# A change to a kernel

A Trainium2 kernel in raw Bass. Each change is traced through the code before it is run; then its result is given, and at the end why.

## The inputs

From the reference program:

~~~python
kernel_name = 'mk_adaln_ffn_d4_seqx_r4_2518c5'
~~~

The reference program's inputs, by name, type and shape:

~~~text
x: float32 [4, 512, 512]
fside_BxSxS_0: float32 [4, 512, 512]
cond_512: float32 [4, 128]
L0_cond_w: float32 [512]
L0_cond_u: float32 [512]
L0_ffn_w1: float32 [2048, 512]
L0_ffn_b1: float32 [2048]
L0_ffn_ln_g: float32 [2048]
L0_ffn_ln_b: float32 [2048]
L0_ffn_w2: float32 [512, 2048]
L0_ffn_b2: float32 [512]
L1_cond_w: float32 [512]
L1_cond_u: float32 [512]
L1_ffn_w_up: float32 [1024, 512]
L1_ffn_w_down: float32 [512, 1024]
L2_cond_w: float32 [512]
L2_cond_u: float32 [512]
L2_ffn_W_gate: float32 [8, 512]
L2_ffn_w_gate_proj: float32 [8, 512, 256]
L2_ffn_w_up_proj: float32 [8, 512, 256]
L2_ffn_w_down_proj: float32 [8, 256, 512]
L3_cond_w: float32 [512]
L3_cond_u: float32 [512]
L3_ffn_SU_ug: float32 [512]
L3_ffn_SU_dp: float32 [2048]
L3_ffn_Wscale_ug: float32 [4096]
L3_ffn_Wscale_dp: float32 [512]
L3_ffn_W_up: float32 [2048, 512]
L3_ffn_W_gate: float32 [2048, 512]
L3_ffn_W_down: float32 [512, 2048]
~~~

## The kernel

This version passes the check below. Parts that the changes do not touch are left out, as marked.

~~~python
from contextlib import ExitStack
import concourse.bass as bass
from concourse import mybir
F32 = mybir.dt.float32
F32R = mybir.dt.float32r
BF16 = mybir.dt.bfloat16
F16 = mybir.dt.float16
U32 = mybir.dt.uint32
ALU = mybir.AluOpType
ACT = mybir.ActivationFunctionType
AXIS = mybir.AxisListType
ds = bass.ds
P = 128
LAYERS = 4
BATCH, TIME, CH = 4, 512, 512
TOK = BATCH * TIME
CT = CH // P
# ... lines 18 to 22 left out
EXPERTS, EXP_H = 8, 256
CHUNK = EXP_H
NCHUNK = 8
HT = CHUNK // P
GU = CT * CHUNK
DN = HT * CH
WCOLS = 2 * GU + DN
# ... lines 30 to 34 left out
ROUTE_COLS = sum(width for _, width in ROUTE_CONSTANTS)
# ... lines 36 to 47 left out
    def at(self, i):
        return self.sem, self.start + (i + 1) * self.step
# ... lines 50 to 80 left out
class Tables:
    def __init__(self, core, scope, c, d, bank):
        self.c, self.d, self.bank, self.events = c, d, bank, core.event
# ... lines 84 to 94 left out
    def cond_sum(self, eng):
        eng.wait_ge(*self.loaded.at(4))
        eng.wait_ge(*self.constants.at(0))
        eng.matmul(self.bank[:, 0:BATCH], self.c["ones"][:, :], self.cond[:, :], start=True, stop=True).then_inc(*self.tf_sum.inc)
    def functions(self, eng):
        eng.wait_ge(*self.constants.at(0))
        eng.wait_ge(*self.tf_sum.at(0))
        eng.activation(self.tf[:, :], self.bank[:, 0:BATCH], ACT.Sigmoid).then_inc(*self.tf_done.inc)
# ... lines 103 to 116 left out
    def of_units(self, eng):
        c = self.c
        eng.wait_ge(*self.loaded.at(4))
        eng.tensor_copy(c["H128"][:, :], self.h128[:, :])
# ... lines 121 to 145 left out
class WholeTransform:
    def __init__(self, core, scope, src, dst, h, bank, name):
        self.src, self.dst, self.h, self.bank = src, dst, h, bank
        self.a, self.out = (core.pair(scope, f"{name}_{n}", [P, CH], F32) for n in ("a", "out"))
# ... lines 150 to 155 left out
    def product(self, eng, i, p):
# ... lines 157 to 159 left out
        eng.matmul(self.bank[:, :], self.h[:, :], self.a[p][:, :], start=True, stop=True).then_inc(*self.multiplied.inc)
    def evacuate(self, eng, i, p):
# ... lines 162 to 164 left out
        eng.activation(self.out[p][:, :], self.bank[:, :], ACT.Copy).then_inc(*self.out_done.inc)
# ... lines 166 to 188 left out
class Wkv:
    def __init__(self, core, scope, c, d, out, layer, slots, gate=None, preloads=(), banks=(),
                 first=0, count=UNITS, tiles=None, added=()):
        self.preloads, self.layer, self.c, self.banks = preloads, layer, c, banks
        self.core, self.slots, self.gate, self.count = core, slots, gate, count
        of_units = lambda t: t[:, first * TIME:(first + count) * TIME]
        self.d, self.out = {k: of_units(d[k]) for k in ("fside", "ek", "ekv")}, of_units(out)
        of_layer = lambda t: t[:, layer * UNITS + first:layer * UNITS + first + count]
        self.tag = f"wkv{layer}_{first}_"
# ... lines 198 to 204 left out
        buf = lambda n: tiles(n) if tiles else [core.sb(scope, f"wkv{layer}_{n}{p}", [P, TIME], F32) for p in range(slots)]
        self.k, self.ek, self.eu, self.ekv = buf("k"), buf("ek"), buf("eu"), buf("ekv")
        self.fd, self.bd, self.fn, self.bn = buf("fd"), buf("bd"), buf("fn"), buf("bn")
    def E(self, name):
        return self.e.setdefault(name, self.core.event(self.tag + name))
# ... lines 210 to 322 left out
    def den_on_tensor(self, eng, i, p):
        bank = self.banks[0]
# ... lines 325 to 330 left out
        for t, part in enumerate(parts):
            last = eng.matmul(bank[:, :], self.c["ident"][:, :], part[p][:, :], start=t == 0, stop=part is parts[-1])
        last.then_inc(*self.E("den").inc)
    def num_on_tensor(self, eng, i, p):
        bank = self.banks[-1]
# ... lines 336 to 341 left out
        for t, part in enumerate((self.k, self.fn, self.bn)):
            last = eng.matmul(bank[:, :], self.c["ident"][:, :], part[p][:, :], start=t == 0, stop=t == 2)
# ... lines 344 to 374 left out
        eng.tensor_tensor(fd, fd, self.bd[p][:, :], ALU.add).then_inc(*self.E("both").inc)
# ... lines 376 to 398 left out
        eng.activation(r0, fd, ACT.Ln, bias=self.c["tiny"][:, :]).then_inc(*self.E("ln").inc)
# ... lines 400 to 405 left out
        eng.activation(r0, r0, ACT.Exp, scale=-1.0).then_inc(*self.E("recip").inc)
# ... lines 407 to 427 left out
    def stored(self, eng):
        for p in range(self.slots):
            eng.wait_ge(*self.sent[p].at((self.count - self.slots + p) // self.slots))
            if not self.layer:
                eng.wait_ge(*self.ek_sent[p].at((self.count - self.slots + p) // self.slots * 2 + 1))
def front(core, c, d, z_out, down_mid):
# ... lines 434 to 436 left out
    E = lambda n: e.setdefault(n, core.event(f"front_{n}"))
# ... lines 438 to 441 left out
    with ExitStack() as s:
# ... lines 443 to 465 left out
        def _(eng):
# ... lines 467 to 493 left out
        def _(eng):
# ... lines 495 to 514 left out
        def _(eng):
# ... lines 516 to 545 left out
        def _(eng):
# ... lines 547 to 590 left out
def layer0(core, c, d, z_in, wkv_out, tern):
    nc = core.nc
    e = {}
    def E(name):
        return e.setdefault(name, core.event(f"l0_{name}"))
# ... lines 596 to 604 left out
    with ExitStack() as s:
        pair = lambda n, w, dt=F32: core.pair(s, f"l0_{n}_", [P, w], dt)
        col = lambda n: core.pair(s, f"l0_{n}_", [P, 1], F32)
# ... lines 608 to 629 left out
        def _(eng):
# ... lines 631 to 660 left out
        def _(eng):
# ... lines 662 to 733 left out
        def _(eng):
# ... lines 735 to 812 left out
        def _(eng):
# ... lines 814 to 867 left out
        def _(eng):
# ... lines 869 to 964 left out
def layer1(core, c, d, ratio, wkv_out, down_mid, down_full, load_up):
    nc = core.nc
    e = {}
    def E(name):
        return e.setdefault(name, core.event(f"l1_{name}"))
# ... lines 970 to 972 left out
    with ExitStack() as s:
        pair = lambda n, w, dt=F32: core.pair(s, f"l1_{n}_", [P, w], dt)
        col = lambda n: core.pair(s, f"l1_{n}_", [P, 1], F32)
# ... lines 976 to 985 left out
        p_g = core.banks(s, "l1_pg", [P, FF1])
# ... lines 987 to 1001 left out
        def _(eng):
# ... lines 1003 to 1027 left out
        def _(eng):
# ... lines 1029 to 1054 left out
            def half_hadamard_h(i, p, m):
                for k in range(CT):
                    for t, part in enumerate((hh, hl)):
                        last = eng.matmul(p_g[:, m * 512:(m + 1) * 512], part[p][:, m * 512 + k * P:m * 512 + (k + 1) * P],
# ... lines 1059 to 1108 left out
        def _(eng):
# ... lines 1110 to 1135 left out
            def round2(i, p):
# ... lines 1137 to 1139 left out
                eng.activation(qm2[p][:, :], p_g[:, :], ACT.Identity, bias=c["pos_round16"][:, :],
# ... lines 1141 to 1187 left out
        def _(eng):
# ... lines 1189 to 1194 left out
        def _(eng):
# ... lines 1196 to 1249 left out
            def max2(i, p):
# ... lines 1251 to 1253 left out
                eng.tensor_reduce(m2[p][:, :], p_g[:, :], AXIS.X, ALU.max, apply_absolute_value=True).then_inc(*E("m2").inc)
# ... lines 1255 to 1261 left out
            hadamard_blocks(eng, H_built, H, c["H128"], 1)
# ... lines 1263 to 1309 left out
class LayerStart:
# ... lines 1311 to 1324 left out
    def load_weights(self, eng, i):
        eng.dma_start(self.raw[:, 0:2 * GU], self.d["gated"][ds(i * (P // BATCH), P), :]).then_inc(*self.w_in.inc)
        eng.dma_start(self.raw[:, 2 * GU:].rearrange("p (h n) -> p h n", h=HT),
# ... lines 1328 to 1331 left out
        self.core, self.c, self.d, self.ratio = core, c, d, ratio
# ... lines 1333 to 1344 left out
    def E(self, name):
        return self.e.setdefault(name, self.core.event(f"in3_{name}"))
# ... lines 1347 to 1364 left out
    def weigh_first(self, eng, i, raw_read, tiles=range(TPB)):
# ... lines 1366 to 1459 left out
def experts(core, c, d, ratio, ratio3, up_front, up_in, block, start):
    nc = core.nc
    e = {}
    def E(name, step=1):
        return e.setdefault(name, core.event(f"moe_{name}", step))
# ... lines 1465 to 1475 left out
    with ExitStack() as s:
# ... lines 1477 to 1481 left out
        columns_of, at = {}, 0
        for name, width in ROUTE_CONSTANTS:
            columns_of[name], at = consts[:, at:at + width], at + width
        before, number, index, lane = (columns_of[n] for n in ("before", "number", "index", "lane"))
# ... lines 1486 to 1492 left out
        of_batch_sum, mask = core.sb(s, "rt_of_batch", [P, EXPERTS], F32), [small(f"mask{p}_", 8) for p in range(2)]
# ... lines 1494 to 1499 left out
        count, ends, passed = (core.sb(s, f"rt_{n}", [P, EXPERTS], F32) for n in ("count", "ends", "passed"))
# ... lines 1501 to 1539 left out
        def _(eng):
# ... lines 1541 to 1601 left out
        def _(eng):
# ... lines 1603 to 1747 left out
        def _(eng):
# ... lines 1749 to 1861 left out
        def _(eng):
# ... lines 1863 to 1893 left out
        def _(eng):
# ... lines 1895 to 1944 left out
            def tables():
                link = lambda ins: links(eng, ins, links.n)
                eng.wait_ge(*E("counts").at(0))
                eng.tensor_tensor(count[:, :], p_count[:, 0:EXPERTS], first_slot[:, :], ALU.subtract).then_inc(*E("counted").inc)
                eng.wait_ge(*E("counted").at(0))
                link(eng.tensor_scalar(blocks, count[:, :], 1.0 / P, 0.49609375, ALU.mult, ALU.add))
# ... lines 1951 to 1993 left out
                if b + 2 < BATCH:
                    for n in range((b + 2) * CT + 2, (b + 3) * CT):
                        z(n)
            one_hot(BATCH - 1)
            tables()
            weights_apart()
            take_list()
            sources()
            for n in range(UNITS):
                x_plus_z(n)
            eng.wait_ge(*E("x_plus_z").at(UNITS - 1))
            w.set_ends(eng)
            for j in range(TURNS + 1):
                for u in unit(j, 1, 0):
                    w.newton(eng, u, u % w.slots)
                for n in block_of(j, 0, 0):
                    hidden(n)
                for u in unit(j, 1, 0):
                    w.quotient(eng, u, u % w.slots)
                for u in unit(j, 1, 1):
                    w.newton(eng, u, u % w.slots)
                for u in unit(j, 1, 1):
                    w.quotient(eng, u, u % w.slots)
                for u in unit(j, 0, 0):
                    w.scan_alone(eng, u, u % w.slots, "scan_d", False)
                for u in unit(j, 0, 0):
                    w.bound(eng, u, u % w.slots)
                for u in unit(j, 0, 0):
                    w.scan_alone(eng, u, u % w.slots, "scan_n", False)
                for n in block_of(j, 0, 1):
                    hidden(n)
                for u in unit(j, 0, 0):
                    w.scan_alone(eng, u, u % w.slots, "scan_d", True)
                for n in block_of(j, 0, 2):
                    hidden(n)
                for u in unit(j, 0, 0):
                    w.scan_alone(eng, u, u % w.slots, "scan_n", True)
                for u in unit(j, 0, 1):
                    w.bound(eng, u, u % w.slots)
                for u in unit(j, 0, 0):
                    w.both(eng, u, u % w.slots)
                for u in unit(j, 0, 1):
                    w.scan_alone(eng, u, u % w.slots, "scan_d", False)
                for u in unit(j, 0, 0):
                    w.den(eng, u, u % w.slots)
                for n in block_of(j, 0, 3):
                    hidden(n)
                for n in block_of(j, 0, 4):
                    hidden(n)
                for u in unit(j, 0, 1):
                    w.scan_alone(eng, u, u % w.slots, "scan_d", True)
                for u in unit(j, 0, 1):
                    w.scan_alone(eng, u, u % w.slots, "scan_n", False)
                for u in unit(j, 0, 1):
                    w.both(eng, u, u % w.slots)
                for u in unit(j, 0, 1):
                    w.den(eng, u, u % w.slots)
                for u in unit(j, 0, 1):
                    w.scan_alone(eng, u, u % w.slots, "scan_n", True)
    def over(eng, *what):
        for name in what:
            if name == "results":
                for p in range(OUTS):
                    eng.wait_ge(*out_sent[p].at((NB - 1 - p) // OUTS))
            elif name == "ratios":
                w.stored(eng)
            elif name == "sources":
                eng.wait_ge(*E("sources").at(0))
                for k in range(2):
                    eng.wait_ge(*E("weight").at(k))
            elif name in ("ratio", "newton"):
                eng.wait_ge(*w.E(name).at(UNITS - 1))
            else:
                eng.wait_ge(*E(name).at(NB - 1))
    return over
def gated_ffn(core, c, d, ratio, block, before, start):
    nc = core.nc
    e = {}
    def E(name, step=1):
        return e.setdefault(name, core.event(f"ffn3_{name}", step))
# ... lines 2074 to 2080 stand in the diff
        wl = core.pair(s, "ffn3_wl", [P, WCOLS], F32R)
        hf = start.h
        hh = [core.pair(s, f"ffn3_hh{t}_", [P, TIME], F32R) for t in range(HT)]
        hl = [core.pair(s, f"ffn3_hl{t}_", [P, TIME], F32R) for t in range(HT)]
        ws, su, out_s = start.ws, start.su, start.out_s
        gate_s = core.sb(s, "ffn3_gate_scale", [P, NCHUNK, BATCH], F32)
        up_s = core.sb(s, "ffn3_up_scale", [P, NCHUNK, BATCH], F32)
        gate_c = core.pair(s, "ffn3_gate_chunk", [P, HT], F32)
        p_g = [core.banks(s, f"ffn3_pg{t}", [P, TIME]) for t in range(HT)]
        p_u = [core.banks(s, f"ffn3_pu{t}", [P, TIME]) for t in range(HT)]
        p_o = core.banks(s, "ffn3_po", [P, CT, TIME])
        p_w = [p_g[0], p_u[0], p_g[1], p_u[1]]
        piece = lambda t, n: t[:, n * TIME:(n + 1) * TIME]
        inp = LayerInput(core, s, c, d, ratio, p_o, (wh[1], wl[1]), start)
        def chunk_w(parts, slot, which, k, o):
            at = {"gate": k * CHUNK, "up": GU + k * CHUNK, "down": 2 * GU + k * CH}[which] + o * P
            return parts[slot // BATCH][:, at:at + P]
        @block.sync
        def _(eng):
            def load(i, slot):
                if slot % BATCH:
                    return
                if i >= BATCH:
                    eng.wait_ge(*w_lo.at(i // BATCH - 1))
                if i == BATCH:
                    eng.wait_ge(*inp.E("cols_of_y").at(UNITS - 1))
                start.load_weights(eng, i)
            def send_out(i, slot):
                if i >= N - BATCH:
                    b = i - (N - BATCH)
                    for o in range(CT):
                        eng.wait_ge(*E("x").at(CT * i + o))
                        at = o * TOK + b * TIME
                        eng.dma_start(d["out"][:, at:at + TIME], c["x"][:, o, b * TIME:(b + 1) * TIME]).then_inc(*out_sent.inc)
            before(eng, "results", "sources")
            for j in range(N + 6):
                if j == 1:
                    before(eng, "ratios")
                for i in due(j, 0, BATCH):
                    inp.load_ratio(eng, i)
                for i in due(j, 0, N):
                    if i:
                        load(i, i % U)
                for i in due(j, BATCH + 1, N):
                    send_out(i, i % U)
            eng.wait_ge(*out_sent.at(CT * BATCH - 1))
        @block.scalar
        def _(eng):
            def high(i, slot):
                if slot % BATCH:
                    return
                eng.wait_ge(*w_in.at(i // BATCH))
                eng.wait_ge(*w2_in[slot // BATCH].at(i // U))
                if i >= U:
                    eng.wait_ge(*E("down").at(CT * (i - U + BATCH) - 1))
                elif i == BATCH:
                    eng.wait_ge(*inp.E("cols_of_y").at(UNITS - 1))
                eng.activation(wh[slot // BATCH][:, :], raw[:, :], ACT.Copy).then_inc(*w_hi.inc)
            def first_high():
                eng.wait_ge(*w_in.at(0))
                for n in range(PIECES):
                    eng.activation(piece(wh[0], n), piece(raw, n), ACT.Copy).then_inc(*E("first_hi").inc)
                eng.wait_ge(*w2_in[0].at(0))
                eng.activation(wh[0][:, 2 * GU:], raw[:, 2 * GU:], ACT.Copy).then_inc(*w_hi.inc)
            def high_turned(m, pieces):
                for n in pieces:
                    eng.wait_ge(*turned.at(PIECES * m + n))
                    eng.activation(piece(wh[m % 2], n), p_w[n][:, :], ACT.Copy).then_inc(*turned_hi.inc)
            def silu(i, slot, t):
                eng.wait_ge(*E(f"gate{t}").at(i))
                if i >= 1:
                    eng.wait_ge(*E(f"hh{t}").at(i - 1))
                    eng.wait_ge(*E(f"hl{t}").at(i - 1))
                if slot % BATCH == 0:
                    eng.wait_ge(*E("chunk_scale").at(i // BATCH))
                scale = gate_c[slot // BATCH][:, t:t + 1]
                eng.activation(hf[t], p_g[t][:, :], ACT.Silu, scale=scale).then_inc(*E(f"silu{t}").inc)
            def high_h(i, slot, t):
                eng.wait_ge(*E(f"h{t}").at(i))
                if i >= 2:
# ... lines 2161 to 2164 left out
            high_turned(0, range(PIECES))
            inp.weigh_first(eng, 0, w_lo)
            inp.gates(eng, 0)
            inp.z_high(eng, 0)
            inp.weigh_first(eng, 1, w_lo)
            def silus(i):
                for t in range(HT):
                    silu(i, i % U, t)
            def high_hs(i):
                for t in range(HT):
                    high_h(i, i % U, t)
            inp.weigh_both(eng, 2, (0, 1))
            inp.gates(eng, 1)
            silus(0)
            inp.weigh_both(eng, 2, (2, 3))
            inp.z_high(eng, 1)
            inp.weigh_both(eng, 3, (0, 1))
            inp.gates(eng, 2)
            high_hs(0)
            silus(1)
            inp.weigh_both(eng, 3, (2, 3))
            inp.z_high(eng, 2)
            inp.gates(eng, 3)
            high_hs(1)
            high(BATCH, BATCH)
            silus(2)
            inp.z_high(eng, 3)
            high_hs(2)
            silus(3)
            high_turned(1, range(PIECES - 1))
            high_hs(3)
            high_turned(1, range(PIECES - 1, PIECES))
            for i in range(BATCH, N):
                silus(i)
                high_hs(i)
                if i % BATCH == 1 and i + 3 < N:
                    high(i + 3, (i + 3) % U)
                if i % BATCH == 2 and i + 2 < N:
                    high_turned((i + 2) // BATCH, range(PIECES))
        @block.gpsimd
        def _(eng):
            def low(i, slot):
                if slot % BATCH:
                    return
                eng.wait_ge(*w_hi.at(i // BATCH))
                eng.tensor_tensor(wl[slot // BATCH][:, :], raw[:, :], wh[slot // BATCH][:, :].bitcast(F32),
                                  ALU.subtract).then_inc(*w_lo.inc)
            def low_h(i, slot):
                for t in range(HT):
                    eng.wait_ge(*E(f"hh{t}").at(i))
                    eng.tensor_tensor(hl[t][slot % 2][:, :], hf[t], hh[t][slot % 2][:, :].bitcast(F32),
                                      ALU.subtract).then_inc(*E(f"hl{t}").inc)
            before(eng, "results", "sources")
            for b in range(BATCH):
                inp.gather(eng, b)
            inp.add_both(eng, 2, range(TPB))
            inp.add_both(eng, 3, (0, 1))
            for i in range(N):
                low_h(i, i % U)
                if i == 0:
                    inp.add_both(eng, 3, (2, 3))
                if i == 1:
                    low(BATCH, BATCH)
                if i % BATCH == 1 and i > BATCH and i + 3 < N:
                    low(i + 3, (i + 3) % U)
        @block.tensor
        def _(eng):
            def product(i, slot, which, t):
                tok = slice(slot % BATCH * TIME, (slot % BATCH + 1) * TIME)
                ps, free, done = (p_g[t], f"silu{t}", f"gate{t}") if which == "gate" else (p_u[t], f"h{t}", f"up{t}")
                eng.wait_ge(*turned_lo.at(PIECES * (i // BATCH) + PIECES - 1))
                if i % BATCH == 3 and i >= BATCH and i + 1 < N:
                    eng.wait_ge(*turned_lo.at(PIECES * (i // BATCH + 1) + p_w.index(ps)))
                if i >= 1:
                    eng.wait_ge(*E(free).at(i - 1))
                n = 0
                for m, k in enumerate(AS_MADE):
                    if i < BATCH:
                        eng.wait_ge(*inp.E("z_low").at(CT * i + m))
                    for part, z in ((wh, inp.zhi), (wh, inp.zlo), (wl, inp.zhi)):
                        last = eng.matmul(ps[:, :], chunk_w(part, slot, which, k, t), z[:, k, tok],
# ... lines 2246 to 2254 stand in the diff
                    for m, k in enumerate(AS_MADE):
                        eng.wait_ge(*inp.E("z_high").at(CT * i + m))
                        for part in (wh, wl):
                            eng.matmul(p_g[t][:, :], chunk_w(part, i, "gate", k, t), inp.zhi[:, k, tok],
                                       start=(m == 0 and part is wh), stop=False)
                for t in range(HT):
                    for m, k in enumerate(AS_MADE):
                        eng.wait_ge(*inp.E("z_low").at(CT * i + m))
                        last = eng.matmul(p_g[t][:, :], chunk_w(wh, i, "gate", k, t), inp.zlo[:, k, tok],
                                          start=False, stop=(m == CT - 1))
                    last.then_inc(*E(f"gate{t}").inc)
            def gate_up(i, slot):
                for t in range(HT):
                    product(i, slot, "gate", t)
                    product(i, slot, "up", t)
            def down(i, slot):
                for t in range(HT):
                    eng.wait_ge(*E(f"hl{t}").at(i))
                eng.wait_ge(*w_lo.at(i // BATCH))
                for o in range(CT):
                    if i >= 1:
                        eng.wait_ge(*E("x").at(CT * (i - 1) + o))
                    n = 0
                    for k in range(HT):
                        for w, h in ((wh, hh), (wh, hl), (wl, hh)):
                            last = eng.matmul(p_o[:, o, :], chunk_w(w, slot, "down", k, o), h[k][slot % 2][:, :],
                                              start=(n == 0), stop=(n == 3 * HT - 1))
                            n += 1
                    last.then_inc(*E("down").inc)
            def turn_weights(m, i, pieces):
                if m:
                    eng.wait_ge(*w_lo.at(m))
                for n in pieces:
                    if not m:
                        eng.wait_ge(*E("first_lo").at(n))
                    if i is not None:
                        eng.wait_ge(*E(("silu", "h")[n % 2] + str(n // 2)).at(i))
                    for t, part in enumerate((wh, wl)):
                        last = eng.matmul(p_w[n][:, :], c["H128"][:, :], piece(part[m % 2], n), start=t == 0, stop=t == 1)
                    last.then_inc(*turned.inc)
            def next_cols(i):
                eng.wait_ge(*inp.E("x").at(CT * i - 1))
                inp.cols_of_y(eng, i)
            before(eng, "zc", "h", "hc", "eo")
            turn_weights(0, None, range(PIECES))
            inp.cols_of_y(eng, 0)
            for i in range(BATCH):
                gates_of_new(i)
                if i + 1 < BATCH:
                    next_cols(i + 1)
                for t in range(HT):
                    product(i, i, "up", t)
                if i == 2:
                    eng.wait_ge(*inp.E("x").at(UNITS - 1))
                    down(0, 0)
            turn_weights(1, 3, range(PIECES - 1))
            down(1, 1)
            turn_weights(1, 3, range(PIECES - 1, PIECES))
            down(2, 2)
            for i in range(BATCH, N + 1):
                if i < N:
                    gate_up(i, i % U)
                m = (i + 2) // BATCH if i % BATCH == 2 and i + 2 < N else None
                if m is not None:
                    turn_weights(m, i, range(PIECES - 1))
                down(i - 1, (i - 1) % U)
                if m is not None:
                    turn_weights(m, i, range(PIECES - 1, PIECES))
        @block.vector
        def _(eng):
            eng.wait_ge(*consts.at(3))
            def chunk_scale(i, slot):
                if i >= U:
                    eng.wait_ge(*E("silu1").at(i - U + BATCH - 1))
                eng.tensor_copy(gate_c[slot // BATCH][:, :], gate_s[:, :, :].rearrange("p b t -> p (b t)")[:, ds(i, HT)]).then_inc(*E("chunk_scale").inc)
            def hidden(i, slot, t):
                eng.wait_ge(*E(f"up{t}").at(i))
                eng.wait_ge(*E(f"silu{t}").at(i))
                if i >= 1:
                    eng.wait_ge(*E(f"hl{t}").at(i - 1))
# ... lines 2335 to 2338 left out
            def add(i, slot):
                tb = slot % BATCH
                x = c["x"][:, :, tb * TIME:(tb + 1) * TIME]
                for o in range(CT):
# ... lines 2343 to 2345 left out
                    eng.scalar_tensor_tensor(x[:, o, :], p_o[:, o, :], out_s[:, o:o + 1], x[:, o, :],
                                             ALU.mult, ALU.add).then_inc(*E("x").inc)
            def first_low():
                for n in range(PIECES):
                    eng.wait_ge(*E("first_hi").at(n))
                    eng.tensor_tensor(piece(wl[0], n), piece(raw, n), piece(wh[0], n).bitcast(F32),
                                      ALU.subtract).then_inc(*E("first_lo").inc)
                eng.wait_ge(*w_hi.at(0))
                for n in range(PIECES, WCOLS // TIME):
                    last = eng.tensor_tensor(piece(wl[0], n), piece(raw, n), piece(wh[0], n).bitcast(F32), ALU.subtract)
# ... lines 2356 to 2364 left out
            def low_turned(m, pieces):
                for n in pieces:
                    eng.wait_ge(*turned_hi.at(PIECES * m + n))
                    eng.tensor_tensor(piece(wl[m % 2], n), p_w[n][:, :], piece(wh[m % 2], n).bitcast(F32),
                                      ALU.subtract).then_inc(*turned_lo.inc)
            first_low()
            low_turned(0, range(PIECES))
            inp.weigh_second(eng, 0)
            inp.gated(eng, 0)
            inp.weigh_second(eng, 1)
            for i in range(1, BATCH):
                inp.gated(eng, i)
# ... lines 2377 to 2381 left out
            low_turned(1, range(PIECES - 1))
            add(1, 1)
            low_turned(1, range(PIECES - 1, PIECES))
            add(2, 2)
            for i in range(BATCH, N + 1):
# ... lines 2387 to 2392 left out
                if m is not None:
                    low_turned(m, range(PIECES - 1))
                add(i - 1, (i - 1) % U)
                if m is not None:
                    low_turned(m, range(PIECES - 1, PIECES))
def build(nc, d, out):
    ctx = ExitStack()
    with ctx:
        core = Core(nc, ctx)
        ratio = nc.dram_tensor("ratio", [P, LAYERS * CT * TOK], F32).ap()
# ... lines 2403 to 2408 left out
        c = {
# ... lines 2410 to 2413 left out
            "H128": sb("H128", [P, P], F32R),
# ... lines 2415 to 2452 left out
def kernel(**inputs):
# ... lines 2454 to 2456 left out
    I = {k: np.asarray(v) for k, v in inputs.items()}
# ... lines 2458 to 2461 left out
    def chunked(gate, up):
        parts = [w.reshape(NCHUNK, CT, P, CHUNK).transpose(0, 2, 1, 3).reshape(NCHUNK * P, GU) for w in (gate, up)]
# ... lines 2464 to 2477 left out
    arrays = {
# ... lines 2479 to 2491 left out
        "route": np.concatenate([route[name] for name, _ in ROUTE_CONSTANTS], axis=1),
# ... lines 2493 to 2508 left out
~~~

## The check

Each version is built for the chip and then run in the instruction-level simulator with its race detector on. The run must end, and the outputs must be finite and agree with the reference within bounds. A version can fail by a data race, a semaphore race, a deadlock, NaN or inf, wrong values, a read of memory that it has not written, or a refusal by the build. The simulator fills memory that was never written with NaN and refuses most reads of bytes that still belong to an earlier tile.

## Change 1, to the kernel above

~~~diff
--- before.py
+++ after.py
@@ -2074,7 +2074,7 @@
     N, U = NCHUNK * BATCH, 2 * BATCH
     w_in, w2_in, consts, out_sent = start.w_in, start.w2_in, start.in_, core.event("out_sent", 16)
     w_hi, w_lo = E("weights_hi"), E("weights_lo")
-    PIECES = 2 * GU // TIME
+    PIECES, BUSY = 2 * GU // TIME, (14, 26, 20, 18)
     turned, turned_hi, turned_lo = E("weights_turned"), E("turned_hi"), E("turned_lo")
     with ExitStack() as s:
         raw, wh = start.raw, core.pair(s, "ffn3_wh", [P, WCOLS], F32R)
@@ -2246,9 +2246,16 @@
                                           start=(n == 0), stop=(n == 3 * CT - 1))
                         n += 1
                 last.then_inc(*E(done).inc)
+            def keep_busy(i, count):
+                if i >= 1:
+                    eng.wait_ge(*inp.E("x").at(CT * i + CT - 1))
+                bank = p_o[:, 0, :] if i >= 1 else p_g[1][:, :]
+                for _ in range(count):
+                    eng.matmul(bank, c["H128"][:, :], piece(wh[0], 0), start=True, stop=True)
             def gates_of_new(i):
                 tok = slice(i * TIME, (i + 1) * TIME)
                 eng.wait_ge(*turned_lo.at(PIECES - 1))
+                keep_busy(i, BUSY[i])
                 for t in range(HT):
                     if i >= 1:
                         eng.wait_ge(*E(f"silu{t}").at(i - 1))
~~~

### Trace

1. The diff, in order.
 - Hunk 1 adds the tuple `BUSY = (14, 26, 20, 18)` beside `PIECES`, which stays 2·1024/512 = 4.
 - Hunk 2 defines `keep_busy(i, count)`: for i >= 1 a wait on `inp.E("x")` at 4i+3, then `count` matmuls of `c["H128"]` by `piece(wh[0], 0)` into `p_g[1]` (i = 0) or `p_o[:, 0, :]` (i >= 1), with no increment.
 - Hunk 2 also calls it in `gates_of_new`, after the wait on `turned_lo` and before the gate products.

2. Operand legality. `c["H128"]` is [128, 128] F32R. `piece(wh[0], 0)` is [128, 512] F32R. The output is 512 fp32 columns, one 2 KiB bank. `turn_weights` issues the same pair, `c["H128"][:, :], piece(part[m % 2], n)`. Nothing new is illegal, and no space is added.

3. Is `wh[0]` piece 0 stable and written? `high_turned(0, ...)` writes it, `low_turned` waits for `turned_hi` before incrementing `turned_lo`, and the tensor queue waits for `turned_lo.at(3)` first. The next write to `wh[0]` is `high(8, 8)`, which waits for `E("down").at(4 * (8 - 8 + 4) - 1)` = down event 15, issued long after the last filler on the tensor queue. Matmuls complete in program order, so that read is covered.

4. i = 0, fourteen matmuls into `p_g[1]`, which is `p_w[2]`. Its readers are scalar `high_turned(0)` and vector `low_turned(0)`. `turned_lo.at(3)` comes after all four vector reads, each behind its `turned_hi`. Later, the gate product for t = 1 opens with `start=(m == 0 and part is wh)` and overwrites the filler; `silu` reads only after `gate1`. The bank is free, with no foreign reader in between.

5. Does the added wait hang? For i = 1 it asks for input x event 7. `next_cols(1)` was already issued, and the scalar queue reaches `inp.gates(eng, 1)` before `silus(0)`. For i = 2, event 11 follows `next_cols(2)`, and `inp.gates(eng, 2)` precedes `high_hs(0)`. The old code also needs event 7 in `next_cols(2)` and event 11 in `next_cols(3)`. Those came after the gate products, which themselves wait for `z_low` of the same batch. For i = 3, event 15 was already required before `down(0, 0)`. The bodies of the input stage are left out, but no printed line makes these events depend on a later tensor instruction.

6. i = 1, twenty-six matmuls into `p_o[:, 0, :]`. The bank is lent to `LayerInput`. `cols_of_y(1)` was issued last, and its reuse guard is `eng.wait_ge(*inp.E("x").at(CT * i - 1))` with i = 2, event 7. The filler waits for that same event, so it writes under the condition used by the next `cols_of_y`. At i = 2 the guard is event 11, again equal to the one in `next_cols(3)`.

7. i = 3, eighteen matmuls. Who used `p_o` last? In the loop at i = 2, after `next_cols(3)` and the up products, stands `eng.wait_ge(*inp.E("x").at(UNITS - 1))` then `down(0, 0)`. That writes `p_o[:, o, :]` for o = 0..3 and increments `E("down")`. The contents are now the feed-forward result of batch 0, no longer columns of the input stage.

8. Its reader is the vector `add`: `eng.scalar_tensor_tensor(x[:, o, :], p_o[:, o, :], ...)`, incrementing `E("x")` of this stage. The next legitimate writer, `down(1, 1)`, waits for `E("x").at(CT * (i - 1) + o)`, which is event 0 for o = 0. What does `keep_busy(3, 18)` wait for? Only `turned_lo.at(3)`, long met, and `inp.E("x").at(15)`, which was met before `down(0, 0)` started. `inp.E("x")` is named `in3_x`, a different event from `ffn3_x`.

9. Could some other wait order the add before the filler? Between `down(0, 0)` and the filler, the tensor queue has no other wait; `silu0` of batch 2 comes after it. So the eighteen writes to bank 0 of `p_o` are free to start right behind `down(0, 0)`, while the vector engine waits for `down` and reads the same bank. Lines 2377 to 2381 hide where `add(0, 0)` sits, but any placement lacks an edge into the filler. The Trainium skill's PSUM page says a TensorE write and a VectorE access in one bank and quadrant must be ordered by semaphore.

10. Ranking. The missing order at i = 3 exists on every schedule. Overwritten values (H128 times weights added to x) would be a consequence where the filler wins. The race detector should meet the unordered write and read of `p_o[:, 0, :]` first. The forecast is a data race.

Verdict before the run: it fails with a data race (chance of passing: 4 in 100).

### Result

The version failed with a data race.

~~~text
PsumBankConflict: PSUM bank conflict (core 0): DVE READ(ffn3_po) and the earlier PE WRITE(ffn3_po) both use PSUM bank 4, partitions 0-31, and nothing orders them: the earlier instruction is PE instruction #3374 and engine DVE is only synchronized with PE instructions through #3338.
Prior Instruction I-14412 :  PE Matmult out=[dt.float32@ffn3_po_set:[[2048, 128], [1, 512]]] in=[dt.float32r@ffn3_wh0_set:[[3072, 128], [1, 512]], dt.float32r@H128_set:[[128, 128], [1, 128]]] start_tensor_calc=True stop_tensor_calc=True tile_size=(128, 128) tile_position=(0, 0) 
Current Instruction I-17377 : DVE TensorScalarPtr wait:S[ffn3_down]>=1 out=[dt.float32@x_set:[[8192, 128], [1, 512]]] in=[dt.float32@ffn3_po_set:[[2048, 128], [1, 512]], dt.float32@ffn3_out_scale_set:[[4, 128], [1, 1]], dt.float32@x_set:[[8192, 128], [1, 512]]] op0=AluOpType.mult reverse0=False op1=AluOpType.add reverse1=False apply_transpose=False is_tensor_scalar_addr=False is_scalar_tensor_tensor=True is_tensor_tensor_scan=False negate_second_output=False  update:S[ffn3_x]++1
~~~

## Trying a fix

Steps 7 to 9 found this fault: PE write I-14412 is a `keep_busy(3, 18)` filler, and DVE read I-17377, waiting on `ffn3_down`, is `add(0, 0)` on `ffn3_po`, bank 4. The fillers need a bank whose last reader is finished before they start.

~~~diff
--- before.py
+++ after.py
@@ -2250,5 +2250,9 @@
                 if i >= 1:
                     eng.wait_ge(*inp.E("x").at(CT * i + CT - 1))
-                bank = p_o[:, 0, :] if i >= 1 else p_g[1][:, :]
+                if i == BATCH - 1:
+                    eng.wait_ge(*E("silu0").at(i - 1))
+                    bank = p_g[0][:, :]
+                else:
+                    bank = p_o[:, 0, :] if i >= 1 else p_g[1][:, :]
                 for _ in range(count):
                     eng.matmul(bank, c["H128"][:, :], piece(wh[0], 0), start=True, stop=True)
~~~

At i = 3 the fillers leave `p_o` alone and write `p_g[0]` after `silu0` event 2, its last reader. The gate product needs that same wait next, so no new cycle arises, whereas a wait for `add(0, 0)` could close one through left-out lines. The gate product then opens with start and overwrites the filler. The remaining risk is a hidden reader of `p_o` at i = 1 or 2, which looks small. Chance of passing: 93 in 100.

The patched version passed the check.

The run confirms that no fault is left in the check; the patched version was not run on a chip. It is a cure: at i = 3 the fillers write `p_g[0]` once its last read is ordered before them. All the fillers stay, but those of i = 3 can no longer start before `silu0` of batch 2. A wait on `E("x").at(0)` would order `p_o` as well; whether it would deadlock rests on left-out lines.

## Why change 1 failed

The rule is from the PSUM page of the Trainium skill: a TensorE write and a VectorE read of one bank and quadrant need a semaphore between them. Before the change, the next writer of `p_o` after `down(0, 0)` was `down(1, 1)`, whose `eng.wait_ge(*E("x").at(CT * (i - 1) + o))` covers the add's read.

A chip would be exposed too (not run). The same page says that such accesses at once raise `PSUM_COLLISION` with wrong data. A filler landing before the read would also replace the result of `down(0, 0)` by H128 times weights.

The trace in hindsight. Steps 7 to 9 decided it, and they hold.

Step 3 is false where it says "The next write to `wh[0]` is `high(8, 8)`": `high(BATCH, BATCH)` writes `wh[1]`, but for i = 8 the slot is 8 % 8 = 0, so `high(i + 3, (i + 3) % U)` at i = 5 is `high(8, 0)`. The down event 15 is right, and so is the conclusion.

Steps 5 and 6 rested on the left-out bodies of `LayerInput`; the patched version keeps the filler in `p_o` for i = 1 and 2 with the same wait, which settles them for the check. Step 9 did not need the left-out place of `add(0, 0)`.

To carry over. When filler matmuls borrow a PSUM bank in an unrolled loop, check for every trip which stage last filled the bank and that the filler waits for that stage's reader; here a wait on the earlier stage's event no longer protected the bank once `down(0, 0)` had used it.
